# A change to a kernel

A Trainium2 kernel in raw Bass. Each change is traced through the code before it is run; then its result is given, and at the end why.

## The inputs

From the reference program:

~~~python
kernel_name = 'mk_flamingo_gated_d1_seqx_r4_9af99c'
~~~

The reference program's inputs, by name, type and shape:

~~~text
x: float32 [8, 256, 256]
ctx_1024: float32 [8, 120, 256]
g_xattn: float32 [1]
g_ffn: float32 [1]
L0_xattn_W: float32 [256, 256]
L0_xattn_b: float32 [256]
L0_ffn_expert_sel: float32 [64, 256]
L0_ffn_keys: float32 [64, 256, 128]
L0_ffn_values: float32 [64, 128, 256]
~~~

## The kernel

This version passes the check below. Parts that the changes do not touch are left out, as marked.

~~~python
from contextlib import ExitStack
import concourse.bass as bass
from concourse import mybir
from concourse.bass import ds
F32 = mybir.dt.float32
BF16 = mybir.dt.bfloat16
I32 = mybir.dt.int32
U32 = mybir.dt.uint32
ALU = mybir.AluOpType
ACT = mybir.ActivationFunctionType
AX = mybir.AxisListType
P = 128
EPS = 1e-5
TABLES = "natural_log_exp_and_others"
class At:
    def __init__(self, offset, register=None, step=0):
        self.offset, self.register, self.step = offset, register, step
    def __add__(self, n):
        return At(self.offset + n, self.register, self.step)
    def __sub__(self, n):
        return self + -n
    @property
    def value(self):
        return self.offset if self.register is None else self.register * self.step + self.offset
    def div(self, n):
        return At(self.offset // n, self.register, self.step // n)
    def mod(self, n):
        return self.offset % n
def after(engine, semaphore, count, each=1):
    if not isinstance(count, At):
        count = At(count)
    if count.register is None and count.offset <= 0:
        return
    engine.wait_ge(semaphore, count.value * each)
def flamingo_block(nc, x, ctx, g_xattn, g_ffn, w_q, b_q, expert_sel, keys, values, out):
    B, S, D = x.shape
    M = ctx.shape[1]
    E = expert_sel.shape[0]
    F = keys.shape[2]
    K = 4
    N = B * S
    C = D // P
    T = N // P
    TB = S // P
    MS = M + E
    OS = D + E
    W = D + 1
    Q = 4
    H = P // Q
    PITCH = P + N
    NOWHERE = float(1 << 20)
    FR = 2
    FE = 16
# ... lines 54 to 62 stand in the diff
    GE, GQ = (MIXED.count(kind) // GROUPS for kind in "eq")
    V = 2
    REST = 30
    RING = 3
    PAIRS = R // 2
    UNITS = N * K // H - Q * Q
    PLACES = UNITS + Q * EARLY
    SPARE = Q * (QUADS + REST * V)
    PAIR = 2 * M
    PT = 2 * TB
    ADDED = (1, 3, 6, 8, 10, 12, 14)
    LATE = 24
    FREE_KEYS, FREE_VALUES = 56, (50, 61)
    LATE_LOADS = 5
    assert (D, M <= P, F, C, TB, E, N * K) == (2 * P, True, P, 2, 2, 64, 8192)
    assert R == PAIRS * V and TILES % 2 == 0 and REST % PAIRS == 0 and SPARE >= PLACES and EARLY % 2 == 0
    assert ALONE + MIXED.count("e") == E and E - LATE >= ALONE and ALONE % R == 0 and MIXED[:2] == "ee"
    assert MIXED == MIXED[:len(MIXED) // GROUPS] * GROUPS
    x_batches = x.rearrange("b (p s) d -> p b (s d)", p=P)
    out_tiles = out.rearrange("b (p s) d -> p b s d", p=P)
    x_slots = nc.dram_tensor("x_slots", [E * PITCH, W], F32).ap()
    slot_blocks = x_slots.rearrange("(e b r) w -> e b (r w)", e=E, r=FR)
    y_rows = nc.dram_tensor("y_rows", [N * K, D], F32).ap()
    y_tiles = y_rows.rearrange("(t p k) d -> p t (k d)", p=P, k=K)
    with ExitStack() as stack:
        def sb(name, shape, dt=F32):
            return stack.enter_context(nc.sbuf_tensor(name, shape, dt))
        def sem(name):
            return stack.enter_context(nc.semaphore(name))
        bank = stack.enter_context(nc.psum_tensor("bank", [P, 8, 512], F32))
        keys_sb = sb("keys_sb", [P, E * C, F])
        values_sb = sb("values_sb", [P, E, D])
        xs = sb("xs", [P, T, D])
        rows = sb("rows", [P, RB * K, W])
        late_keys = keys_sb[:].rearrange("p e f -> p (e f)")[:, (E - LATE) * C * F:]
        late_values = values_sb[:].rearrange("p e d -> p (e d)")[:, (E - LATE) * D:]
# ... lines 99 to 101 left out
        padding = late_values[:, LATE * D - FR * W:LATE * D]
        assert C * B * MS + B * M <= (FREE_KEYS - E + LATE) * C * F and B * OS <= (FREE_VALUES[0] - E + LATE) * D
        assert (FREE_VALUES[1] - E + LATE) * D <= LATE * D - FR * W
# ... lines 105 to 108 left out
        hidT = shared[:, 0:2 * RING * P].rearrange("p (u n) -> p u n", u=2 * RING)
        routing = sb("routing", [P, Q * C * F])
        keys_now = [shared[:, 2 * RING * P:2 * RING * P + Q * C * F].rearrange("p (a f) -> p a f", a=Q),
                    routing[:].rearrange("p (a f) -> p a f", a=Q)]
        values_now = sb("values_now", [P, 2, Q, D])
# ... lines 114 to 129 left out
        before = sb("before", [P, P], BF16)
# ... lines 131 to 143 left out
        xT = sb("xT", [P, 2 * RING, D])
# ... lines 145 to 157 left out
        quad_out = chosen[:].rearrange("p t k e -> p (t k e)").bitcast(F32).rearrange("p (n f) -> p n f", f=F)
# ... lines 159 to 177 left out
        early_rows = sb("early_rows", [1, Q * EARLY], I32)
        early_experts = sb("early_experts", [1, Q * EARLY], I32)
        alone_rows = sb("alone_rows", [1, ALONE], I32)
        mixed_rows = sb("mixed_rows", [1, GROUPS, GE + Q * GQ], I32)
        expert_of = sb("expert_of", [1, SPARE], I32)
        rest_rows = sb("rest_rows", [1, SPARE - Q * QUADS], I32)
        used_i = sb("used_i", [1, 2], I32)
        turns_i = sb("turns_i", [1, 1], I32)
        xg = rows[:, 0:R, :]
        keys_early = late_values[:, 0:2 * Q * C * F].rearrange("p (n a f) -> p n a f", n=2, a=Q)
        assert 2 * Q * C * F <= (FREE_VALUES[0] - E + LATE) * D
        y_sb = rows[:, R:2 * R, 0:D]
        xgT = xT
        yg = keys_sb[:].rearrange("p (t a) f -> p t (a f)", t=T)
        diag = values_sb[:].rearrange("p e d -> p (e d)")[:, 0:len(ADDED) * K * P].rearrange(
            "p (t k n) -> p t k n", t=len(ADDED), k=K)
        pX, pPT, pO, rank_ps = bank[:, 0, 0:D], bank[0:M, 5, 0:P], bank[:, 6, 0:OS], bank[:, 4, 0:E]
        pS, pStat = bank[:, 2, 0:MS], bank[0:2, 3, 0:PT * P]
        ctx_ps = bank[:, 7, 0:C * PAIR]
        pBias, pCS = bank[0:2, 1, 0:PAIR], bank[0:M, 1, 256:256 + 2 * E]
        pSel, pBq = bank[:, 1, 256:256 + C * E], bank[:, 1, 0:C]
# ... lines 199 to 205 stand in the diff
        ctx_in = [sem(f"ctx_in{i}") for i in range(B // 2)]
        x_in = [sem(f"x_in{i}") for i in range(B)]
        wq_in, bq_in, sel_in, g_in, weights_in = (sem(f"{n}_in") for n in ("wq", "bq", "sel", "g", "weights"))
        ident_ok, ident_zero, ones_ok, consts_ok, g_exp, g_own, tanh_ok = (
            sem(n) for n in ("ident_ok", "ident_zero", "ones_ok", "consts_ok", "g_exp", "g_own", "tanh_ok"))
        sel_own, sel_ok, sel_T, selT_ok, bq_T, wsum_ok, bq_ok = (
            sem(n) for n in ("sel_own", "sel_ok", "sel_T", "selT_ok", "bq_T", "wsum_ok", "bq_ok"))
        c_T, c_Tc, c_M, c_Mc, c_B, c_Bc, c_S, c_Sc = (
            sem(f"c_{n}") for n in ("T", "Tc", "M", "Mc", "B", "Bc", "S", "Sc"))
        a_stats, a_var, a_ln, a_std, a_rstd, a_st, a_stc = (
            sem(f"a_{n}") for n in ("stats", "var", "ln", "std", "rstd", "st", "stc"))
        a_T, a_Tc, a_S, a_dot, a_max, a_exp, a_PT, a_PTc, a_inv, a_O, a_x2 = (
            sem(f"a_{n}") for n in ("T", "Tc", "S", "dot", "max", "exp", "PT", "PTc", "inv", "O", "x2"))
        b_own, b_u, b_stats, b_var, b_ln, b_rstd, b_odds, b_score, b_top, b_at, b_hot = (
            sem(f"b_{n}") for n in ("own", "u", "stats", "var", "ln", "rstd", "odds", "score", "top", "at", "hot"))
        p_R, p_picked, p_pos, p_row, p_rows = (sem(f"p_{n}") for n in ("R", "picked", "pos", "row", "rows"))
        scattered = [sem(f"scattered{i}") for i in range(RB)]
        padding_ok, padded, late_in = sem("padding_ok"), sem("padded"), sem("late_in")
        r_count, r_own, r_first, r_units, r_end, r_unit, r_block, r_early, r_table, gates_ok = (
            sem(n) for n in ("r_count", "r_own", "r_first", "r_units", "r_end", "r_unit", "r_block", "r_early",
                             "r_table", "gates_ok"))
        r_landed = sem("r_landed")
        e_Q, e_Qc = sem("e_Q"), sem("e_Qc")
        xg_in = [sem(f"xg_in{i}") for i in range(PAIRS)]
        e_T, e_Tc, e_H, e_h, e_Y, e_y, e_at, e_keys, e_values = (
            sem(f"e_{n}") for n in ("T", "Tc", "H", "h", "Y", "y", "at", "keys", "values"))
# ... lines 232 to 244 left out
        mixed_at = {t: K * sum(len(g) for g in mixed_groups[:n + 1]) for n, g in enumerate(mixed_groups) for t in g}
        units = [(0, 1), (1, 2)] + [(b, b + 2) for b in range(2, B, 2)]
        groups = [(0, 2), (2, 4)] + [(t, t + PT) for t in range(PT, T, PT)]
        def unit_of_batch(b):
            return next(n for n, (first, last) in enumerate(units) if first <= b < last)
        def group_of_tile(t):
            return next(n for n, (first, last) in enumerate(groups) if first <= t < last)
        FIRST = 5
        CONTEXT_T, CONTEXT_M, CONTEXT_BS, STAT_T = {8: 3}, {5: 3, 9: 4}, {6: 3, 10: 4}, {6: 3, 10: 4}
        def kind_of(t):
            if t < EARLY or t >= TILES:
                return "q"
            return "e" if t < EARLY + ALONE else MIXED[t - EARLY - ALONE]
        def expert_at(t):
            return sum(kind_of(s) == "e" for s in range(t))
        def quad_at(t):
            return sum(kind_of(s) == "q" for s in range(t))
        quad_tiles = [t for t in range(TILES) if kind_of(t) == "q"]
        assert all(t // 2 < u // 2 for t, u in zip(quad_tiles[EARLY - 1:], quad_tiles[EARLY:]))
        EARLY_PAIRS = EARLY // 2
        def place_in(t):
            return (t + Q) % R
        def slots_in(p):
            def landed(pair):
                return sum(16 if kind_of(t) == "e" else 16 * Q for t in (2 * pair, 2 * pair + 1))
            return At(sum(landed(n) for n in range(p.mod(PAIRS), p.offset + 1, PAIRS)), p.register, 2 * 16 * Q)
        def rows_by(p):
            return min(p + 2 + (p > EARLY_PAIRS + 1), TILES // 2)
        def hidden_by(p):
            return min(p + 1 + (p > EARLY_PAIRS + 2), TILES // 2)
        def begun(by, p):
# ... lines 276 to 281 stand in the diff
                early_experts[0:1, 0:Q * EARLY], engines=[eng.engine], min_val=0, max_val=E - 1,
                skip_runtime_bounds_check_because="they are sums over one expert's number at most")[1]
            return [experts[Q * n:Q * n + Q] for n in range(EARLY)]
        def rest_used(eng):
            eng.wait_ge(r_table, TABLE)
            return nc.values_load_multi_w_load_instructions(
                used_i[0:1, 1:2], engines=[eng.engine], min_val=0, max_val=REST * V,
                skip_runtime_bounds_check_because="it follows from a sum over experts of ceil((count - P) / H)")[1][0]
        def block_experts(eng, quad, quads):
            experts = nc.values_load_multi_w_load_instructions(
                expert_of[0:1, ds((quad.value) * Q, Q * quads)], engines=[eng.engine], min_val=0, max_val=E - 1,
                skip_runtime_bounds_check_because="they are sums over one expert's number at most")[1]
            return [experts[Q * n:Q * n + Q] for n in range(quads)]
        def rest_turns(eng, turn, used):
            with eng.If(used > 0):
                with eng.Fori(0, REST // PAIRS) as i:
                    for n in range(PAIRS):
                        with eng.If(used > i * R + n * V):
                            turn(At(TILES // 2 + n, i, PAIRS), At(QUADS + n * V, i, R))
        @block.sync
        def _(sp):
            def context_in(n):
                b = slice(2 * n, 2 * n + 2)
                sp.dma_start(ctx_sb[:, b, 0:D], ctx[b].rearrange("b m d -> m b d")).then_inc(ctx_in[n], 16)
            def tokens_in(b):
                sp.dma_start(xs[:, TB * b:TB * (b + 1), :].rearrange("p s d -> p (s d)"),
# ... lines 308 to 310 left out
            sp.dma_start(wq_sb, w_q.rearrange("(c p) q -> p c q", p=P)).then_inc(wq_in, 16)
# ... lines 312 to 318 left out
            def weights(n):
                sp.dma_start(keys_sb[:, n * C:(n + 8) * C, :], k_src[:, n * C:(n + 8) * C, :]).then_inc(weights_in, 16)
                sp.dma_start(values_sb[:, n:n + 8, :], v_src[:, n:n + 8, :]).then_inc(weights_in, 16)
            for n in range(0, E - LATE, 8):
                weights(n)
            def late_keys_in(first, last):
                sp.dma_start(keys_sb[:, first * C:last * C, :], k_src[:, first * C:last * C, :]).then_inc(late_in, 16)
            def late_values_in(first, last):
                sp.dma_start(values_sb[:, first:last, :], v_src[:, first:last, :]).then_inc(late_in, 16)
            sp.wait_ge(padding_ok, 2)
            for e in range(0, E, FE):
                sp.dma_start(slot_blocks[e:e + FE, 0:P // FR, :].rearrange("e b w -> b e w"),
                             padding[P // 4:P - P // 4].rearrange("b (e w) -> b e w", e=1).broadcast_to([P // FR, FE, FR * W])
                             ).then_inc(padded, 16)
            def rows_at(table, count):
                return nc.values_load_multi_w_load_instructions(
                    table, engines=[sp.engine], min_val=0, max_val=E * PITCH - P,
                    skip_runtime_bounds_check_because="they are slots of the expert or the padding in front")[1]
            def buffer_free(p):
                after(sp, e_T, p - PAIRS + 1, 2)
                after(sp, e_at, p - PAIRS + 1, 2)
            def load_last(t, first):
                sp.dma_start(xg[:, place_in(t), :], x_slots[ds(first, P), :]).then_inc(xg_in[t % R // 2], 16)
            def load_blocks(t, firsts):
                for a, first in enumerate(firsts):
                    sp.dma_start(xg[a * H:(a + 1) * H, place_in(t), :], x_slots[ds(first, H), :]).then_inc(xg_in[t % R // 2], 16)
            def turn_alone(first, at_rows=None):
                at_rows = at_rows or rows_at(alone_rows[0:1, first:first + R], R)
                for u in range(R):
                    t = EARLY + first + u
                    if t % 2 == 0:
                        buffer_free(At(t // 2))
                    load_last(t, at_rows[u])
            def group_mixed(n):
                at_rows = rows_at(mixed_rows[0:1, n, :], GE + Q * GQ)
                e, q = 0, GE
                each = len(MIXED) // GROUPS
                for t in range(EARLY + ALONE + n * each, EARLY + ALONE + (n + 1) * each):
                    if t % 2 == 0:
                        buffer_free(At(t // 2))
                    if kind_of(t) == "e":
                        load_last(t, at_rows[e])
                        e += 1
                    else:
                        load_blocks(t, at_rows[q:q + Q])
                        q += Q
            late_keys_in(FREE_KEYS, E)
            late_values_in(*FREE_VALUES)
            sp.wait_ge(a_S, T)
# ... lines 368 to 378 stand in the diff
            for n in range(RB):
# ... lines 380 to 386 stand in the diff
                turn_alone(first)
            sp.wait_ge(r_first, 2)
            sp.wait_ge(r_table, 1)
            for n in range(GROUPS):
                group_mixed(n)
            used = rest_used(sp)
            def turn(p, quad):
                at_rows = rows_at(rest_rows[0:1, ds(((quad - QUADS).value) * Q, Q * V)], Q * V)
                buffer_free(p)
                for u in range(V):
                    load_blocks(p.offset * 2 + u, at_rows[Q * u:Q * u + Q])
            rest_turns(sp, turn, used)
            def written(p):
                sp.wait_ge(y_out[p % PAIRS], 2 * 16 * len(range(p % PAIRS, p + 1, PAIRS)))
            for p in range(TILES // 2 - PAIRS, TILES // 2):
                written(p)
            with sp.If(used > 0):
                for n in range(REST):
                    with sp.If(used > n * V):
                        written(TILES // 2 + n)
            sp.wait_ge(gates_ok, 1)
            for t in range(T):
                after(sp, yg_in[t % 4], t // 4, 16)
                sp.dma_start(yg[:, t, :], y_tiles[:, t, :]).then_inc(yg_in[t % 4], 16)
            sp.wait_ge(out_done, 16 * (B + 1))
        @block.gpsimd
        def _(pool):
# ... lines 414 to 434 left out
            iota(over_col[:], [[0, 1]], base=P + P - (H - 1), channel_multiplier=PITCH).then_inc(consts_ok, 1)
            iota(early_at[:], [[0, 1]], base=P + P - (H - 1), channel_multiplier=PITCH).then_inc(consts_ok, 1)
            iota(expert_col[:], [[0, 1]], channel_multiplier=1).then_inc(consts_ok, 1)
            iota(block_off[:], [[-H, PLACES]], base=-P - H).then_inc(consts_ok, 1)
            last_slot = pool.to_reg(E * PITCH - 1)
            last_result = pool.to_reg(N * K - 1)
            for t in range(T):
                pool.wait_ge(p_rows, 2 * (t + 1))
                pool.wait_ge(p_pos, t + 1)
                for k in range(K):
                    pool.indirect_dma_start(
                        x_slots, bass.IndirectOffsetOnAxis(ap=pos_i[:, t * K + k:t * K + k + 1].bitcast(U32), axis=0),
                        rows[:, t % RB * K + k, :], None,
                        bounds_check=last_slot, oob_is_err=False).then_inc(scattered[t % RB], 16)
# ... lines 449 to 462 left out
        def _(pe):
            def context_T(n):
                pe.wait_ge(ctx_in[n], 16)
                after(pe, c_Mc, n + 1 if n else 0)
                after(pe, c_B, n + 1 if n else 0)
                for c in range(C):
                    for b in range(2):
                        mm = pe.transpose(ctx_ps[:, c * PAIR + b * M:c * PAIR + (b + 1) * M],
                                          ctx_sb[:, 2 * n + b, c * P:(c + 1) * P], ident[0:M, 0:M])
                mm.then_inc(c_T, 1)
            def context_M(n):
                first, last = units[n]
                pe.wait_ge(c_Tc, first // 2 + 1)
                after(pe, c_Mc, n)
                at, width = first % 2 * M, (last - first) * M
                for cq in range(C):
                    for c in range(C):
                        mm = pe.matmul(ctx_ps[:, cq * PAIR + at:cq * PAIR + at + width],
                                       wq_sb[:, c, cq * P:(cq + 1) * P],
                                       ctxT[:, c, at:at + width], start=c == 0, stop=c == C - 1)
                mm.then_inc(c_M, 1)
            def context_B(n):
                first, last = units[n]
                pe.wait_ge(c_Tc, first // 2 + 1)
                after(pe, c_Bc, n)
                after(pe, c_Sc, n)
                at, width = first % 2 * M, (last - first) * M
                for c in range(C):
                    mm = pe.matmul(pBias[:, 0:width], col_sb[:, c, :], ctxT[:, c, at:at + width],
                                   start=c == 0, stop=c == C - 1)
                mm.then_inc(c_B, 1)
            def context_S(n):
                first, last = units[n]
                pe.wait_ge(c_Tc, first // 2 + 1)
                for b in range(first, last):
                    at = b % 2 * M
                    for c in range(C):
                        mm = pe.matmul(pCS[:, (b - first) * E:(b - first + 1) * E], ctxT[:, c, at:at + M],
                                       m_sb[:, c, 0, M:MS], start=c == 0, stop=c == C - 1)
                mm.then_inc(c_S, 1)
            def x_T(t):
                if t % TB == 0:
                    pe.wait_ge(x_in[t // TB], 16)
                after(pe, a_Tc, t)
                for c in range(C):
                    mm = pe.transpose(pX[:, c * P:(c + 1) * P], xs[:, t, c * P:(c + 1) * P], ident[:])
                mm.then_inc(a_T, 1)
            def stat_T(n):
                pe.wait_ge(a_std, n + 1)
                after(pe, a_stc, n)
                first, last = groups[n]
                for t in range(first, last):
                    mm = pe.transpose(pStat[:, (t - first) * P:(t - first + 1) * P], mv1[:, t, :], ident[:])
                mm.then_inc(a_st, 1)
            def choices(t, mask):
                for k in range(K):
                    mm = pe.matmul(rank_ps, mask[:], chosen[:, t % 4, k, :], start=False, stop=False,
                                   skip_group_check=True)
                return mm
            pe.wait_ge(ident_ok, 1)
            for n in range(8):
                pe.matmul(bank[:, 6, 0:P], ident[:], ident[:], start=True, stop=True)
# ... lines 525 to 533 left out
            def scores(t):
# ... lines 535 to 538 left out
                after(pe, b_own, t)
# ... lines 540 to 550 left out
            def attended(t):
# ... lines 552 to 555 left out
                after(pe, b_u, t)
# ... lines 557 to 566 left out
            for c in range(C):
                mm = pe.transpose(pSel[:, c * E:(c + 1) * E], sel_sb[:, c * P:(c + 1) * P], ident[0:E, 0:E])
            mm.then_inc(sel_T, 1)
# ... lines 570 to 627 left out
                    context_T(CONTEXT_T[s])
            pe.wait_ge(p_picked, T)
            choices(T - 1, from_).then_inc(r_count, 1)
            pe.wait_ge(r_units, 2)
            pe.matmul(end_ps, upto[0:E, 0:E], units_bf[:], start=True, stop=True).then_inc(r_end, 1)
            pe.matmul(total_ps, ones_bf[0:E, 0:E], units_bf[:], start=True, stop=True).then_inc(r_end, 1)
            for n in range(2):
                pe.wait_ge(r_unit, 2 * n + 2)
                pe.matmul(lead_ps, lead[:], unit_of, start=n == 0, stop=False, skip_group_check=True).then_inc(r_block, 1)
                pe.matmul(expert_ps, expert_col[:], unit_of, start=n == 0, stop=False,
                          skip_group_check=True).then_inc(r_block, 1)
            pe.wait_ge(weights_in, 16 * 2 * (E - LATE) // 8)
            def slots_T(p, ring):
                after(pe, xg_in[p.mod(PAIRS)], slots_in(p))
                for u in range(2):
                    for c in range(C):
                        mm = pe.transpose(pT(ring)[:, u * D + c * P:u * D + (c + 1) * P],
                                          xg[:, place_in(2 * p.mod(PAIRS) + u), c * P:(c + 1) * P], ident[:])
                mm.then_inc(e_T, 2)
            def hidden(u, ring, expert):
                for c in range(C):
# ... lines 649 to 675 stand in the diff
                                 start=True, stop=True)
            def result_quad(u, ring, bank_of, quad):
                after(pe, e_values, quad + 1, Q)
                for a in range(Q):
                    mm = pe.matmul(pY(bank_of)[a * H:(a + 1) * H, u * D:(u + 1) * D],
# ... lines 681 to 691 stand in the diff
                after(pe, e_y, 2 * (p - 1))
                for u in range(2):
                    mm = result_quad(u, p, p % 2, At(2 * p + u))
                mm.then_inc(e_Y, 2)
            pe.wait_ge(c_Mc, len(units))
# ... lines 697 to 709 stand in the diff
                pe.wait_ge(e_Tc, 2 * n + 2)
                for u, t in quads_of(n):
                    quad_rows(u, n % RING, At(quad_at(t)))
                for u in range(2):
                    t = 2 * n + u
                    if kind_of(t) == "e":
                        mm = hidden(u, n % RING, expert_at(t))
                if not quads_of(n):
                    mm.then_inc(e_H, 2)
            def quads_turned(n):
                for u, t in quads_of(n):
                    quad_turned(u, n % RING, At(quad_at(t))).then_inc(e_H, 2)
            def results(p):
                pe.wait_ge(e_h, 2 * p + 2)
                after(pe, e_y, 2 * (p - 1))
                for u in range(2):
                    t = 2 * p + u
# ... lines 727 to 733 stand in the diff
                for n in begun(rows_by, p):
                    slots_T(At(n), n % RING)
                for n in begun(hidden_by, p):
                    quads_turned(n)
                results(p)
            used = rest_used(pe)
            def turn(p, quad):
                slots_T(p, 0)
                after(pe, e_Tc, p + 1, 2)
                for u in range(V):
                    mm = hidden_quad(u, 0, quad + u)
                mm.then_inc(e_H, 2)
                after(pe, e_h, p + 1, 2)
                for u in range(V):
                    mm = result_quad(u, 0, 0, quad + u)
                mm.then_inc(e_Y, 2)
            rest_turns(pe, turn, used)
            pe.transpose(bank[0:M, 0, 0:P], ident[:, 0:M], ident[:]).then_inc(experts_done, 1)
            for n, t in enumerate(ADDED):
                pe.wait_ge(diag_ok, n + 1)
                pe.wait_ge(yg_in[t % 4], 16 * (t // 4 + 1))
                after(pe, y_added, n - 1)
                pe.matmul(pSum(n % 2), ident[:], xs[:, t, :], start=True, stop=False)
                for k in range(K):
                    mm = pe.matmul(pSum(n % 2), diag[:, n, k, :], yg[:, t, k * D:(k + 1) * D],
                                   start=False, stop=k == K - 1)
                mm.then_inc(y_sum, 1)
        @block.scalar
        def _(act):
# ... lines 763 to 767 left out
            def context_T(n):
                act.wait_ge(c_T, n + 1)
                after(act, c_B, n + 1 if n else 0)
                after(act, c_S, n + 1 if n else 0)
                act.copy(ctxT.rearrange("p c m -> p (c m)"), ctx_ps).then_inc(c_Tc, 1)
            def context_M(n):
                first, last = units[n]
                act.wait_ge(c_M, n + 1)
                act.copy(m_sb[:, :, first:last, 0:M],
                         ctx_ps.rearrange("p (c b m) -> p c b m", c=C, b=2)[:, :, first % 2:first % 2 + last - first, :]
                         ).then_inc(c_Mc, 1)
            def context_B(n):
                first, last = units[n]
                act.wait_ge(c_B, n + 1)
                after(act, c_S, n + 1 if n else 0)
                act.copy(bias_sb[:, first * M:last * M], pBias[:, 0:(last - first) * M]).then_inc(c_Bc, 1)
            def context_S(n):
                first, last = units[n]
                act.wait_ge(c_S, n + 1)
                act.copy(ctx_sb[:, first:last, D:OS],
# ... lines 788 to 794 left out
            def stat_T(n):
                first, last = groups[n]
                act.wait_ge(a_st, n + 1)
                after(act, a_S, last - 2 * PT)
                at = first % (2 * PT)
                act.copy(statT[:, at:at + last - first, :].rearrange("p t n -> p (t n)"),
                         pStat[:, 0:(last - first) * P]).then_inc(a_stc, 1)
            def x_T(t):
                act.wait_ge(a_T, t + 1)
                act.copy(xT[:, t % 2, :], pX).then_inc(a_Tc, 1)
# ... lines 805 to 810 left out
            def row_copies(t):
                n = t % RB * K
                act.wait_ge(p_row, t + 1)
                act.copy(rows[:, n:n + K, D:W],
                         result_row[:, t * K:(t + 1) * K].rearrange("p (k a) -> p k a", a=1)).then_inc(p_rows, 1)
                act.copy(rows[:, n + 1:n + K, 0:D],
# ... lines 817 to 822 left out
            def exponentials(t):
# ... lines 824 to 826 left out
                act.copy(own_dot[:, t % 2, :], pS[:, M:MS]).then_inc(b_own, 1)
# ... lines 828 to 832 left out
            act.copy(col_sb[:, :, 1:2], pBq.rearrange("p (c a) -> p c a", a=1)).then_inc(bq_ok, 1)
# ... lines 834 to 836 left out
            act.copy(m_sb[:, :, 0:2, M:MS],
# ... lines 838 to 886 left out
                if s - 1 in CONTEXT_BS:
                    context_B(CONTEXT_BS[s - 1])
                    context_S(CONTEXT_BS[s - 1])
                if s - 1 in STAT_T:
                    stat_T(STAT_T[s - 1])
                if live(s - 1):
                    probs_T(s - 1)
                if live(s - 2):
                    row_copies(s - 2)
                if live(s):
                    exponentials(s)
                if live(s + 1):
                    x_T(s + 1)
                if s - 1 in CONTEXT_M:
                    context_M(CONTEXT_M[s - 1])
                if s - 1 in CONTEXT_T:
                    context_T(CONTEXT_T[s - 1])
                if s in STAT_T:
                    deviation(STAT_T[s])
                if live(s - 1):
                    deviation_behind(s - 1)
# ... lines 908 to 949 stand in the diff
                results_out(At(p), p % 2)
                for n in rows_of[1:]:
                    rows_out(At(n), n % RING)
            used = rest_used(act)
            def turn(p, quad):
                rows_out(p, 0)
                results_out(p, 0)
            rest_turns(act, turn, used)
            for b in range(B):
                for t in range(TB * b, TB * (b + 1)):
                    if t in ADDED:
                        act.wait_ge(y_sum, ADDED.index(t) + 1)
                        act.copy(xs[:, t, :], pSum(ADDED.index(t) % 2)).then_inc(y_added, 1)
                for part in ([slice(0, TB)] if b < B - 1 else [slice(0, 1), slice(1, TB)]):
                    tiles = range(TB * b + part.start, TB * b + part.stop)
                    for t in tiles:
                        if t in ADDED:
                            act.wait_ge(y_added, ADDED.index(t) + 1)
                        else:
                            act.wait_ge(y_mixed, mixed_at[t])
                    act.dma_start(out_tiles[:, b, part, :], xs[:, tiles.start:tiles.stop, :]).then_inc(out_done, 16)
        @block.vector
        def _(dve):
# ... lines 973 to 982 left out
            dve.memset(padding, 0.0).then_inc(padding_ok, 1)
            dve.wait_ge(padding_ok, 1)
            dve.memset(padding.rearrange("e (r w) -> e r w", r=FR)[:, :, D:W], NOWHERE).then_inc(padding_ok, 1)
# ... lines 986 to 1034 left out
            def row(t):
                n = t % RB * K
                dve.wait_ge(b_rstd, t + 1)
                after(dve, scattered[t % RB], t // RB, 16 * K)
# ... lines 1039 to 1096 left out
            for s in range(FIRST, T + 3):
# ... lines 1098 to 1107 left out
                if s - 3 == EARLY_T:
                    dve.scalar_tensor_tensor(out=on_diag[:], in0=rank_ps[0:E, :], scalar=float(P - (H - 1)),
# ... lines 1110 to 1136 left out
            own(dve.tensor_scalar(count_i[:, 2:4], count_i[:, 0:2], H.bit_length() - 1, None, ALU.logical_shift_right))
# ... lines 1138 to 1146 left out
            dve.scalar_tensor_tensor(out=lead[:], in0=lead_from[:], scalar=float(H), in1=end_at[:],
# ... lines 1148 to 1150 left out
            own(dve.tensor_scalar(late_base[:], total_ps[:, 0:1], float(Q * EARLY), None, ALU.max),
# ... lines 1152 to 1157 left out
            own(dve.tensor_tensor(row_f[:, 0:Q * EARLY], lead_ps[:, 0:Q * EARLY], block_off[:, 0:Q * EARLY], ALU.add))
            dve.tensor_scalar(early_rows[:], row_f[:, 0:Q * EARLY], 0.0, None, ALU.max).then_inc(r_early, 1)
            dve.tensor_copy(early_experts[:], expert_ps[:, 0:Q * EARLY]).then_inc(r_early, 1)
            own(dve.tensor_scalar(done, iota_f[0:E, :], late_end[:, 0:1], None, ALU.is_ge))
            dve.scalar_tensor_tensor(out=lead[:], in0=late_start[:], scalar=float(H), in1=end_at[:],
# ... lines 1163 to 1167 left out
            dve.tensor_scalar(mixed_rows[:, :, GE:],
                              row_f[:, Q * EARLY:Q * QUADS].rearrange("p (n a) -> p n a", a=Q * GQ), 0.0,
# ... lines 1170 to 1177 left out
            def relu(p, ring):
                after(dve, e_H, p + 1, 2)
                dve.tensor_scalar(hidT[:, 2 * ring:2 * ring + 2, :].rearrange("p u n -> p (u n)"),
                                  pH(ring), 0.0, None, ALU.max).then_inc(e_h, 2)
            def keep_places(p):
                after(dve, xg_in[p.mod(PAIRS)], slots_in(p))
                n = place_in(2 * p.mod(PAIRS))
                dve.tensor_copy(result_at[:, ds(p.value * 2, 2)].rearrange("p (u a) -> p u a", a=1),
                                xg[:, n:n + 2, D:W]).then_inc(e_at, 2)
            def keys_out(quad, experts, keys_of=None):
                keys_of = keys_now[quad.mod(2)] if keys_of is None else keys_of
                for a, expert in enumerate(experts):
                    dve.tensor_copy(keys_of[:, a, :],
                                    keys_sb[:, ds(expert * C, C), :].rearrange("p c f -> p (c f)")).then_inc(e_keys, 1)
            def values_out(quad, experts):
                for a, expert in enumerate(experts):
                    dve.tensor_copy(values_now[:, quad.mod(2), a, :],
                                    values_sb[:, ds(expert, 1), :].rearrange("p a n -> p (a n)")).then_inc(e_values, 1)
            experts = early_block_experts(dve)
            dve.wait_ge(weights_in, 16 * 2 * (E - LATE) // 8)
            dve.wait_ge(a_O, T)
            keys_out(At(0), experts[0])
# ... lines 1200 to 1213 stand in the diff
                        if n == 0:
                            dve.wait_ge(late_in, 16 * LATE_LOADS)
                            dve.wait_ge(r_table, TABLE)
                        experts += block_experts(dve, At(EARLY + n * GQ), GQ)
                for n in begun(hidden_by, p):
                    if n == EARLY_PAIRS:
                        keep_places(At(n))
                    relu(At(n), n % RING)
                for n in begun(rows_by, p):
                    keep_places(At(n))
                for quad, t in enumerate(quad_tiles):
                    if quad >= EARLY and t // 2 == p + 4:
                        keys_out(At(quad), experts[quad])
                    if quad >= EARLY and t // 2 == p + 2:
                        dve.wait_ge(e_Y, quad_tiles[quad - 2] // 2 * 2 + 2)
                        values_out(At(quad), experts[quad])
            used = rest_used(dve)
            def turn(p, quad):
                experts = block_experts(dve, quad, V)
                keep_places(p)
                for u in range(V):
                    keys_out(quad + u, experts[u])
                after(dve, e_Y, p, 2)
                for u in range(V):
                    values_out(quad + u, experts[u])
                relu(p, 0)
# ... lines 1240 to 1243 left out
            for n, t in enumerate(ADDED):
# ... lines 1245 to 1247 left out
            def combine(parts):
                n = mixed[0]
                for k in range(K):
                    for u, (t, at) in enumerate(parts):
                        after(dve, y_mixed, n + len(parts) * (k - 1) + u + 1)
                        dve.scalar_tensor_tensor(
                            out=xs[:, t, at], in0=yg[:, t, k * D + at.start:k * D + at.stop],
                            scalar=gate[:, t, k:k + 1], in1=xs[:, t, at], op0=ALU.mult, op1=ALU.add).then_inc(y_mixed, 1)
# ... lines 1256 to 1276 left out
~~~

## The check

Each version is built for the chip and then run in the instruction-level simulator with its race detector on. The run must end, and the outputs must be finite and agree with the reference within bounds. A version can fail by a data race, a semaphore race, a deadlock, NaN or inf, wrong values, a read of memory that it has not written, or a refusal by the build. The simulator fills memory that was never written with NaN and refuses most reads of bytes that still belong to an earlier tile. The race detector takes semaphore waits and drains, with what follows from them, as order. Queue order serves between TensorE's matmuls and transposes, except in the row-tile case below; on another engine it does not order a compute instruction's write after an earlier compute instruction's read, whatever the distance. It also counts as data races, when nothing orders them, two engines on one PSUM bank and 32-partition quadrant, reads included; two matmuls from different row tiles of one tiling mode into one bank and quadrant; and two Pool instructions in which different Q7 cores both read or both write the same 16 partitions, the cores being counted from each operand's start partition. A wait on an engine's compute instruction covers its earlier compute instructions. Most reads of SBUF or PSUM bytes last written under another tensor's name are refused, padding included.

## Change 1, to the kernel above

~~~diff
--- before.py
+++ after.py
@@ -54,9 +54,9 @@
     RB = 5
     R = 10
     ALONE = 40
-    EARLY = 6
+    EARLY = 4
     EARLY_T = 12
-    MIXED = "eeeeqeeeeeqeee" * 2
+    MIXED = "eeeqeeeqeeeqeee" * 2
     GROUPS = 2
     TILES = EARLY + ALONE + len(MIXED)
     QUADS = EARLY + MIXED.count("q")
@@ -199,7 +199,7 @@
         def pT(i): return bank[:, i, :]
         def pH(i): return bank[:, (3, 6, 7)[i], 0:2 * P]
         def pY(i): return bank[:, 4 + i, :]
-        def pQ(i): return bank[:, (6, 7, 3)[i], 2 * P:2 * P + F]
+        def pQ(i, u): return bank[:, (6, 7, 3)[i], 2 * P + u * F:2 * P + (u + 1) * F]
         def pSum(i): return bank[:, 6 + i, 0:D]
         end_ps, total_ps = bank[0:E, 3, 0:2], bank[0:E, 3, 4:6]
         lead_ps, expert_ps = bank[0:1, 5, 0:PLACES], bank[0:1, 4, E:E + PLACES]
@@ -276,6 +276,10 @@
             return range(by(p - 1) if p > EARLY_PAIRS or by is rows_by else EARLY_PAIRS, by(p))
         def quads_of(p):
             return [(u, 2 * p + u) for u in range(2) if kind_of(2 * p + u) == "q"]
+        def early_block_rows(eng):
+            return nc.values_load_multi_w_load_instructions(
+                early_rows[0:1, 0:Q * EARLY], engines=[eng.engine], min_val=0, max_val=E * PITCH - P,
+                skip_runtime_bounds_check_because="they are slots of the expert or the padding in front")[1]
         def early_block_experts(eng):
             eng.wait_ge(r_early, 2)
             experts = nc.values_load_multi_w_load_instructions(
@@ -368,11 +372,11 @@
             late_keys_in(E - LATE, FREE_KEYS)
             sp.wait_ge(padded, 16 * E // FE)
             sp.wait_ge(r_early, 1)
-            blocks = rows_at(early_rows[0:1, 0:Q * EARLY], Q * EARLY)
+            first_blocks = early_block_rows(sp)
             for n in range(RB):
                 sp.wait_ge(scattered[n], 16 * K * len(range(n, EARLY_T + 1, RB)))
             for t in range(EARLY):
-                load_blocks(t, blocks[Q * t:Q * t + Q])
+                load_blocks(t, first_blocks[Q * t:Q * t + Q // 2])
             sp.wait_ge(a_O, T)
             sp.wait_ge(r_first, 1)
             first_rows = rows_at(alone_rows[0:1, 0:2 * R], 2 * R)
@@ -380,7 +384,7 @@
                 sp.wait_ge(scattered[n], 16 * K * len(range(n, T, RB)))
             for first in range(0, 2 * R, R):
                 turn_alone(first, first_rows[first:first + R])
-            sp.wait_ge(e_H, 2 * 2)
+            sp.wait_ge(e_Q, EARLY)
             late_values_in(E - LATE, FREE_VALUES[0])
             late_values_in(FREE_VALUES[1], E)
             for first in range(2 * R, ALONE, R):
@@ -649,27 +653,27 @@
                     mm = pe.matmul(pH(ring)[:, u * P:(u + 1) * P], keys_sb[:, expert * C + c, :],
                                    xgT[:, 2 * ring + u, c * P:(c + 1) * P], start=c == 0, stop=c == C - 1)
                 return mm
-            def hidden_quad(u, ring, quad, keys_of=None):
+            def hidden_quad(u, ring, quad):
                 after(pe, e_keys, quad + 1, Q)
-                keys_of = keys_now[quad.mod(2)] if keys_of is None else keys_of
                 for a in range(Q):
                     for c in range(C):
                         at = c * P + a * H
                         mm = pe.matmul(pH(ring)[:, u * P + a * H:u * P + (a + 1) * H],
-                                       keys_of[:, a, c * F:(c + 1) * F],
+                                       keys_now[quad.mod(2)][:, a, c * F:(c + 1) * F],
                                        xgT[:, 2 * ring + u, at:at + H], start=c == 0, stop=c == C - 1)
                 return mm
-            def quad_rows(u, ring, quad):
+            def quad_rows(u, ring, quad, keys_of=None):
                 after(pe, e_keys, quad + 1, Q)
+                keys_of = keys_now[quad.mod(2)] if keys_of is None else keys_of
                 for c in range(C):
                     for a in range(Q):
                         at = c * P + a * H
-                        mm = pe.matmul(pQ(ring)[a * H:(a + 1) * H, :], xgT[:, 2 * ring + u, at:at + H],
-                                       keys_now[quad.mod(2)][:, a, c * F:(c + 1) * F], start=c == 0, stop=c == C - 1,
+                        mm = pe.matmul(pQ(ring, u)[a * H:(a + 1) * H, :], xgT[:, 2 * ring + u, at:at + H],
+                                       keys_of[:, a, c * F:(c + 1) * F], start=c == 0, stop=c == C - 1,
                                        tile_position=(0, a * H))
                 mm.then_inc(e_Q, 1)
             def quad_turned(u, ring, quad):
-                after(pe, e_Qc, quad - EARLY + 1)
+                after(pe, e_Qc, quad + 1)
                 return pe.transpose(pH(ring)[:, u * P:(u + 1) * P], quad_out[:, quad.mod(2), :], ident[:])
             def result(u, ring, bank_of, expert):
                 return pe.matmul(pY(bank_of)[:, u * D:(u + 1) * D], hidT[:, 2 * ring + u, :], values_sb[:, expert, :],
@@ -681,11 +685,14 @@
                                    hidT[:, 2 * ring + u, a * H:(a + 1) * H], values_now[:, quad.mod(2), a, :],
                                    start=True, stop=True, tile_position=(0, a * H))
                 return mm
-            def early_hidden(p):
+            def early_rows_of(p):
                 pe.wait_ge(e_Tc, 2 * p + 2)
                 for u in range(2):
                     quad = 2 * p + u
-                    mm = hidden_quad(u, p, At(quad), keys_early[:, quad - 2, :, :] if quad in (2, 3) else None)
+                    quad_rows(u, p, At(quad), keys_early[:, quad - 2, :, :] if p else None)
+            def early_turned(p):
+                for u in range(2):
+                    mm = quad_turned(u, p, At(2 * p + u))
                 mm.then_inc(e_H, 2)
             def early_results(p):
                 pe.wait_ge(e_h, 2 * p + 2)
@@ -697,13 +704,12 @@
             pe.wait_ge(r_table, TABLE)
             slots_T(At(0), 0)
             slots_T(At(1), 1)
-            early_hidden(0)
-            slots_T(At(2), 2)
-            early_hidden(1)
+            early_rows_of(0)
+            early_turned(0)
+            early_rows_of(1)
             early_results(0)
-            early_hidden(2)
+            early_turned(1)
             early_results(1)
-            early_results(2)
             def hidden_rows(n):
                 if n == (EARLY + ALONE) // 2:
                     pe.wait_ge(late_in, 16 * LATE_LOADS)
@@ -727,7 +733,7 @@
                     mm = (result(u, p % RING, p % 2, expert_at(t)) if kind_of(t) == "e" else
                           result_quad(u, p % RING, p % 2, At(quad_at(t))))
                 mm.then_inc(e_Y, 2)
-            slots_T(At(EARLY_PAIRS), 0)
+            slots_T(At(EARLY_PAIRS), EARLY_PAIRS % RING)
             for p in range(EARLY_PAIRS, TILES // 2):
                 for n in begun(hidden_by, p):
                     hidden_rows(n)
@@ -908,42 +914,41 @@
             def rows_out(p, ring):
                 after(act, e_T, p + 1, 2)
                 act.copy(xgT[:, 2 * ring:2 * ring + 2, :].rearrange("p u d -> p (u d)"), pT(ring)).then_inc(e_Tc, 2)
-            def quad_rows_out(quad, ring):
-                after(act, e_Q, quad - EARLY + 1)
-                act.copy(quad_out[:, quad.mod(2), :], pQ(ring)).then_inc(e_Qc, 1)
+            def quad_rows_out(quad, ring, u):
+                after(act, e_Q, quad + 1)
+                act.copy(quad_out[:, quad.mod(2), :], pQ(ring, u)).then_inc(e_Qc, 1)
             def results_out(p, bank_of):
                 after(act, e_Y, p + 1, 2)
                 after(act, y_out[p.mod(PAIRS)], p.div(PAIRS), 2 * 16)
                 n = 2 * p.mod(PAIRS)
                 act.copy(y_sb[:, n:n + 2, :], pY(bank_of).rearrange("p (u d) -> p u d", d=D)).then_inc(e_y, 2)
-            def early_values(quad):
-                for a, expert in enumerate(early_experts_of[quad]):
-                    act.copy(values_now[:, quad % 2, a, :],
-                             values_sb[:, ds(expert, 1), :].rearrange("p a n -> p (a n)")).then_inc(e_values, 1)
             def rows_landed(t):
                 act.wait_ge(scattered[t % RB], 16 * K * len(range(t % RB, t + 1, RB)))
-            early_experts_of = early_block_experts(act)
-            act.wait_ge(weights_in, 16 * 2 * (E - LATE) // 8)
-            early_values(0)
-            early_values(1)
+            act.wait_ge(padded, 16 * E // FE)
+            act.wait_ge(r_early, 1)
+            first_blocks = early_block_rows(act)
+            for n in range(RB):
+                act.wait_ge(scattered[n], 16 * K * len(range(n, EARLY_T + 1, RB)))
+            for t in range(EARLY):
+                for a in range(Q // 2, Q):
+                    act.dma_start(xg[a * H:(a + 1) * H, place_in(t), :],
+                                  x_slots[ds(first_blocks[Q * t + a], H), :]).then_inc(xg_in[t // 2], 16)
             rows_out(At(0), 0)
+            quad_rows_out(At(0), 0, 0)
+            quad_rows_out(At(1), 0, 1)
             rows_out(At(1), 1)
-            rows_out(At(2), 2)
             rows_landed(EARLY_T)
             results_out(At(0), 0)
-            early_values(2)
-            early_values(3)
+            quad_rows_out(At(2), 1, 0)
+            quad_rows_out(At(3), 1, 1)
             rows_landed(EARLY_T + 1)
             results_out(At(1), 1)
-            early_values(4)
-            early_values(5)
-            results_out(At(2), 0)
             rows_landed(EARLY_T + 2)
-            rows_out(At(EARLY_PAIRS), 0)
+            rows_out(At(EARLY_PAIRS), EARLY_PAIRS % RING)
             for p in range(EARLY_PAIRS, TILES // 2):
                 for n in begun(hidden_by, p):
                     for u, t in quads_of(n):
-                        quad_rows_out(At(quad_at(t)), n % RING)
+                        quad_rows_out(At(quad_at(t)), n % RING, u)
                 rows_of = list(begun(rows_by, p))
                 for n in rows_of[:1]:
                     rows_out(At(n), n % RING)
@@ -1200,14 +1205,15 @@
             keys_out(At(1), experts[1])
             keys_out(At(2), experts[2], keys_early[:, 0, :, :])
             keys_out(At(3), experts[3], keys_early[:, 1, :, :])
+            values_out(At(0), experts[0])
+            values_out(At(1), experts[1])
             keep_places(At(0))
             relu(At(0), 0)
-            keys_out(At(4), experts[4])
-            keys_out(At(5), experts[5])
             keep_places(At(1))
+            dve.wait_ge(e_Y, 2)
+            values_out(At(2), experts[2])
+            values_out(At(3), experts[3])
             relu(At(1), 1)
-            keep_places(At(2))
-            relu(At(2), 2)
             for p in range(EARLY_PAIRS, TILES // 2):
                 for n in range(GROUPS):
                     if p == quad_tiles[EARLY + n * GQ] // 2 - 4:
~~~

### Trace

1. Hunks in order.
 - Constants: EARLY 6→4, MIXED becomes 2×15 tiles with three "q" each.
 - `pQ(i)`→`pQ(i, u)`: banks 6, 7, 3, columns 256+128u to 384+128u.
 - New `early_block_rows`, which reads `early_rows`.
 - SP: loads blocks 0 and 1 of each early tile; its late load waits on `e_Q` ≥ 4 instead of `e_H` ≥ 4.
 - PE: `hidden_quad` loses `keys_of`, `quad_rows` gains it; `quad_turned` counts `e_Qc` from quad 0; early pairs go rows → turned → results.
 - PE: the first later pair uses ring `EARLY_PAIRS % RING`.
 - ACT: `quad_rows_out(quad, ring, u)`; value copies removed; two block DMAs per early tile added; new early order.
 - DVE: does the early values itself; keys 4 and 5 and pair 2 dropped from the early part.

2. Constants. Each 15-tile string has 12 e and 3 q, so TILES = 4+40+30 = 74, QUADS = 4+6 = 10, GE = 12, GQ = 3. PLACES = 240+16 = 256 ≤ SPARE = 4·(10+60) = 280. 40+24 = 64 = E. `MIXED[:2]` is "ee". Quad tiles are 0-3, 47, 51, 55, 62, 66, 70, in pairs 0, 0, 1, 1, 23, 25, 27, 31, 33, 35. The assertion on increasing pairs starts at `quad_tiles[EARLY - 1:]` and holds. `mixed_rows[:, :, GE:]` takes 2×12 from columns 16 to 40 of `row_f`: sizes agree. Group 1 starts at odd tile 59; its pair 29 was freed at t=58 in group 0. Closed.

3. Split loads. Early tile t goes to place t+4, so `rows` slots 4-7. Token tiles 1, 6, 11 owned those slots, and both SP and ACT wait for every scatter through tile 12; tiles 13-15 use slots 12-19 and 0-3. Does the shared semaphore count work? Each tile gets 2·16 from SP and 2·16 from ACT, so pair 0 reaches 128, which is `slots_in(0)` = 2·64. The Trainium skill's DMA page says only the full count proves landing, and partial counts of two DMAs can mix; the wait is for the total. The next loads on `xg_in[0]` are pair 5, behind `buffer_free` on `e_T` and `e_at` ≥ 2. ACT also waits `padded` and `r_early` before reading the row numbers. Closed.

4. The late load. `keys_early` lies in `late_values`, and `sp.wait_ge(e_Q, EARLY)` precedes `late_values_in(E - LATE, ...)`. Quads 2 and 3 read `keys_early` in `early_rows_of(1)` and bring `e_Q` to 3 and 4. That wait also covers DVE's writes through `e_keys` ≥ 16. There are still five late loads. Closed.

5. Progress of the early part.
 - PE: slots_T 0, 1; rows(0) needs `e_Tc` ≥ 2; turned(0) needs `e_Qc` 1, 2; rows(1) needs `e_Tc` ≥ 4; results(0) needs `e_h` ≥ 2; turned(1) needs `e_Qc` 3, 4; results(1) needs `e_h` ≥ 4 and `e_values` ≥ 16.
 - ACT: rows_out(0), quad out 0, 1, rows_out(1), results_out(0) at `e_Y` ≥ 2, quad out 2, 3, results_out(1).
 - DVE: keys 0-3, values 0-1, relu(0) at `e_H` ≥ 2, wait `e_Y` ≥ 2, values 2-3, relu(1).
 Each wait is met by something ahead of it; no cycle. DVE overwrites `values_now` only after `e_Y` ≥ 2, so results(0) has read it.

6. Early PSUM, pair 0. `early_rows_of(0)` calls `quad_rows` for u=0 and u=1 with ring 0. `pQ(0, 0)` is bank 6 columns 256:384 and `pQ(0, 1)` is bank 6 columns 384:512, both over partitions 0-127. Each call ends in `mm.then_inc(e_Q, 1)`. ACT runs `quad_rows_out(At(0), 0, 0)`: `after(act, e_Q, quad + 1)` waits for `e_Q` ≥ 1, then `act.copy(quad_out[...], pQ(ring, u))` reads bank 6. Is PE kept out of bank 6 meanwhile? The second call starts with `after(pe, e_keys, quad + 1, Q)`, that is `e_keys` ≥ 8, a DVE count that has nothing to do with ACT's copy. `e_Qc` is first awaited in `early_turned(0)`, after both calls. ACT's wait is for 1, not 2. So ACT's read for quad 0 and PE's eight matmuls for quad 1 touch bank 6 in all four quadrants with no order either way. Disjoint columns do not help: the skill's PSUM page says two engines collide by bank and quadrant, whatever the address. The suspicion stands.

7. Pair 1, the same question. `pQ(1, 0)` and `pQ(1, 1)` are both bank 7. ACT reaches `quad_rows_out(At(2), 1, 0)` only after `results_out(At(0), 0)`, which waits `e_Y` ≥ 2. PE issues that in `early_results(0)`, behind both calls of `early_rows_of(1)`, and the wait covers PE's earlier matmuls. Ordered; pair 0 has no such wait.

8. `quad_out` reuse. Quad 2 overwrites index 0 after `e_Q` ≥ 3, and PE's transpose of quad 0 lies before that in queue order: covered. It is a view of `chosen`; `e_Q` ≥ 1 implies `e_keys` ≥ 4, so DVE's routing instructions ahead of keys_out(0) are done. The printed `choices` matmuls also precede on PE. Early transposes go to bank 3, then bank 6 after `e_Qc` ≥ 3: ACT's bank 6 reads are finished.

9. Later quads. Each pair has one quad, so step 6 cannot recur. Keys for quad 6 (pair 27) go to `keys_now[0]` at p=23, after relu(24), whose `e_H` wait covers quad 4's `quad_rows` in pair 23. Values for quad 6 at p=25 wait `e_Y` ≥ 48, which is pair 23. Group experts are loaded at p=19 and p=27, four pairs before the pair of the group's first quad. Pair 2 uses ring 2 on PE, ACT and DVE alike (`n % RING`). For `y_sb`, pair 1 writes row slots 12-13 after tile 13 landed, and pair 3 writes 16-17 after tile 14. Closed.

10. Weighing. Shapes, counts, progress and later reuse close. One fault remains: on bank 6, ACT's copy of quad 0 is released by `e_Q` ≥ 1 while PE may be writing quad 1 into the same bank and quadrants. The missing order does not depend on timing, and it comes at the first early pair. The forecast is a data race, a PSUM bank conflict between TensorE and ScalarE.

Verdict before the run: it fails with a data race (chance of passing: 4 in 100).

### Result

The version failed with a data race.

~~~text
PsumBankConflict: PSUM bank conflict (core 0): Activation READ(bank) and the earlier PE WRITE(bank) both use PSUM bank 6, partitions 0-31, and nothing orders them: the earlier instruction is PE instruction #358 and engine Activation is only synchronized with PE instructions through #353.
Prior Instruction I-2459 :  PE Matmult out=[dt.float32@bank_set+3456:[[4096, 32], [1, 128]]] in=[dt.float32@routing_set+128:[[1024, 128], [1, 128]], dt.float32@xT_set+384:[[1536, 128], [1, 32]]] start_tensor_calc=False stop_tensor_calc=True tile_size=(128, 32) tile_position=(0, 0) 
Current Instruction I-3928 : ACT TensorCopy wait:S[e_Q]>=1 out=[dt.float32@chosen_set:[[512, 128], [1, 128]]] in=[dt.float32@bank_set+3328:[[4096, 128], [1, 128]]]  update:S[e_Qc]++1
~~~

## Trying a fix

Step 6 found this fault. ACT's I-3928, released by `e_Q` >= 1, reads `pQ(0, 0)` at 3328; PE's I-2459 writes `pQ(0, 1)` at 3456, both in bank 6. PE #358 is quad 1's matmul for c=1, a=0, five beyond the covered #353. ACT must await both quads.

~~~diff
--- before.py
+++ after.py
@@ -935,4 +935,5 @@
                                   x_slots[ds(first_blocks[Q * t + a], H), :]).then_inc(xg_in[t // 2], 16)
             rows_out(At(0), 0)
+            act.wait_ge(e_Q, 2)
             quad_rows_out(At(0), 0, 0)
             quad_rows_out(At(1), 0, 1)
~~~

With `e_Q` >= 2, ACT's first copy follows all sixteen matmuls of pair 0, and PE's next write to bank 6 waits for `e_Qc` >= 3. No cycle arises: quad 1 needs only `e_Tc` >= 2 and `e_keys` >= 8, both supplied independently of the copy. Pair 1 is already ordered through `e_Y`. The remaining risk is a hidden fault in left-out lines, such as a reader of `chosen` still unordered with the earlier `quad_out` write. Chance of passing: 83 in 100.

The patched version passed the check.

The run confirms that `act.wait_ge(e_Q, 2)` cures the race and that no second fault lay behind it for the check; nothing was run on a chip. It gives up only the overlap of ACT's first copy with quad 1's matmuls, which the rule forbids in one bank and quadrant. A PE wait for `e_Qc` ≥ 1 between pair 0's two `quad_rows` calls would also serve. The forecast's "quad 1 needs only" omits `r_table` and the `xg_in` waits ahead. Its doubt about `chosen` guessed at left-out lines.

## Why change 1 failed

The rule is stated by the check and by the PSUM page of the Trainium skill: two engines may not use one bank and quadrant at the same time, even at disjoint columns. Before the change the early pairs went through `hidden_quad` into `pH`, read by DVE after `e_H` for both tiles, and each later pair that went through `quad_rows` held one quad.

A chip is exposed too: that page reports a collision error and mostly wrong data for colliding readers when the accesses overlap (not run here).

The trace in hindsight. The forecast was right. Step 6 decided it, and step 7 correctly cleared pair 1: PE issues `early_results(0)` after `early_rows_of(1)`, so `e_Y` ≥ 2 covers both calls. The pass of the patched version, which adds one ACT wait for pair 0 and none for pair 1, bears that out. It also settles for the check the doubts closed in steps 3, 4, 5, 8 and 9: the shared `xg_in` count of 128, the late load behind `e_Q` ≥ 4, early progress, `quad_out` reuse and later quads. One sentence of step 9 is too wide: "Each pair has one quad" holds only for the later pairs that go through `quad_rows`. The pairs of `rest_turns` hold two, but they use `hidden_quad` and `pH`, not `pQ`, so the step's conclusion stands.

To carry over. When a change places two results of one loop in the same PSUM bank and signals each separately, check that each read by another engine is ordered against every write to that bank and quadrant, not merely after the write of its own columns. Either the reader waits for the later write, or the later write waits for the read.
